# A change to a kernel

A Trainium2 kernel in raw Bass. Each change is traced through the code before it is run; then its result is given, and at the end why.

## The inputs

The reference program's inputs, by name, type and shape:

~~~text
x: float32 [32, 100, 256]
ctx_1024: float32 [32, 361, 256]
L0_xattn_Wq: float32 [256, 256]
L0_xattn_bq: float32 [256]
L0_xattn_Wk: float32 [256, 256]
L0_xattn_bk: float32 [256]
L0_xattn_Wv: float32 [256, 256]
L0_xattn_bv: float32 [256]
L0_xattn_gamma: float32 [256]
L0_xattn_beta: float32 [256]
L0_ffn_ln_g: float32 [256]
L0_ffn_ln_b: float32 [256]
L0_ffn_rW: float32 [256, 8]
L0_ffn_rb: float32 [8]
L0_ffn_W1: float32 [8, 256, 512]
L0_ffn_b1: float32 [8, 512]
L0_ffn_W2: float32 [8, 512, 256]
L0_ffn_b2: float32 [8, 256]
~~~

## The kernel

This version passes the check below. Parts that the changes do not touch are left out, as marked.

~~~python
import concourse.bass as bass
from concourse import mybir
from contextlib import ExitStack
FP32 = mybir.dt.float32
BF16 = mybir.dt.bfloat16
I32 = mybir.dt.int32
U32 = mybir.dt.uint32
ALU = mybir.AluOpType
ACT = mybir.ActivationFunctionType
AXIS = mybir.AxisListType
B, Q, D = 32, 100, 256
KEYS = 361
H, DH = 16, 16
E, HF = 8, 512
EPS = 1e-5
KT = 3
KPAD = KT * 128
LAST = KEYS - 2 * 128
PROD = [0, 0, 0, 1, 1, 2]
QPART = [0, 1, 2, 0, 1, 0]
ROWS = 16 * len(PROD)
MROW = 125
QPAD = 128
G = 4
NG = G * KT
TINY = 1e-30
FIRST = 4
X_LOADS = [slice(0, FIRST), slice(FIRST, 12), slice(12, 22), slice(22, B)]
X_PER = {-1: 10, 0: 5, 1: 5}
X_PARTS = [slice(0, FIRST), slice(FIRST, 12), slice(12, B)]
SCORES_LAG, GUARD_LAG, VALUES_LAG = 4, 5, 7
NT = (2 * B * Q + E * 127) // 128
ROW = D + 2
CH = 16
class Batch:
    def __init__(self, turn, c):
        self.index = turn * 3 + c if c or isinstance(turn, int) else turn * 3
        self.slot = c % 3
        self.turn = turn + c // 3 if c // 3 else turn
        self.known = isinstance(turn, int)
    def valid(self):
        return not self.known or 0 <= self.index < B
class Tile:
    def __init__(self, turn, c):
        self.known = isinstance(turn, int)
        self.base, self.c = turn, c
        self.index = turn * 4 + c if c or self.known else turn * 4
        self.slot = c % 2
        self.ring = c % 4
        self.pair = turn * 2 + c // 2 if c // 2 or self.known else turn * 2
        self.turn = turn + c // 4 if c // 4 else turn
    def later(self, n):
        return Tile(self.base, self.c + n)
def after(eng, sem, value):
    if isinstance(value, int) and value <= 0:
        return
    eng.wait_ge(sem, value)
def lagging(turn, i, s, lag):
    return Batch(turn, i + (s - lag) // NG), (s - lag) % NG
def pipeline(eng, iteration, first=1, last=9):
    for i in range(-3, 3 * first):
        iteration(0, i)
    with eng.Fori(first, last) as turn:
        for r in range(3):
            iteration(turn, r)
    for i in range(3 * last, 35):
        iteration(0, i)
def build(nc, x, ctx_t, wq_t, bq, wk_t, bk, wv_t, bv, gamma, beta, ln_g, ln_b, rw, rb, w1, b1, w2, b2,
          ident_d, route_c, sum_c, zscr, zf_d, odd_d, out):
    es = ExitStack()
    with es:
        def sem(name):
            return es.enter_context(nc.semaphore(name))
        def sb(stack, name, shape, dt=FP32):
            return stack.enter_context(nc.sbuf_tensor(name, shape, dt))
        def pb(stack, name, shape, dt=FP32):
            return stack.enter_context(nc.psum_tensor(name, shape, dt))
        x_all = sb(es, "x_all", [Q, B, D])
        logits = sb(es, "logits", [Q, B, E])
        rw_s = sb(es, "rw_s", [128, 2, E])
        rb_s = sb(es, "rb_s", [Q, E])
        w1_s = sb(es, "w1_s", [128, 2, E, HF])
        ident = sb(es, "ident", [128, 128])
        mean0 = sb(es, "mean0", [Q, B])
        rstd0 = sb(es, "rstd0", [Q, B])
        x_loaded = [sem(f"x_loaded{k}") for k in range(4)]
        k_const, q_const, v_const, tail_const = sem("k_const"), sem("q_const"), sem("v_const"), sem("tail_const")
        ones_loaded = sem("ones_loaded")
        stacks_zeroed = sem("stacks_zeroed")
        w1_loaded = sem("w1_loaded")
        x2_step = sem("x2_step")
        zeros_written = sem("zeros_written")
        memsets, pad_written, ones_written = sem("memsets"), sem("pad_written"), sem("ones_written")
        ln0_step = sem("ln0_step")
        stats0_done = sem("stats0_done")
        x2_stored = sem("x2_stored")
        wt = sb(es, "wt", [Q, 2, B])
        att = ExitStack()
        with att:
            stats0 = sb(att, "stats0", [Q, B, 6])
            ln0 = [sb(att, f"ln0_{k}", [Q, B]) for k in range(4)]
            ct = sb(att, "ct", [128, 3, 2, KPAD])
            wq_s = sb(att, "wq_s", [128, 2, D])
            wk_s = sb(att, "wk_s", [128, 2, D])
            wv_s = sb(att, "wv_s", [128, 2, D])
            bq_s = sb(att, "bq_s", [128, 2])
            bk_s = sb(att, "bk_s", [128, 2])
            bv_s = sb(att, "bv_s", [128, D])
            row_c = [sb(att, f"row_c{k}", [Q, D]) for k in range(4)]
            drow = sb(att, "drow", [Q, D])
            dt_s = sb(att, "dt_s", [128, 2, Q])
            q_part = sb(att, "q_part", [128, 3, 3, 2, QPAD], BF16)
            q_rest = sb(att, "q_rest", [128, 2, Q])
            k_part = sb(att, "k_part", [128, 3, 3, 2, KEYS], BF16)
            zero_rows = sb(att, "zero_rows", [MROW - ROWS, 8 * QPAD], BF16)
            ones_row = sb(att, "ones_row", [128 - MROW, KEYS], BF16)
            k_rest = sb(att, "k_rest", [128, 2, KEYS])
            k_stack = sb(att, "k_stack", [128, 3, H, KEYS], BF16)
            q_stack = sb(att, "q_stack", [128, 3, H, QPAD], BF16)
            v_raw = sb(att, "v_raw", [128, KT * H, DH])
            v_neg = sb(att, "v_neg", [128, KT * H, DH])
            v_aug = sb(att, "v_aug", [128, 3, KT * H, 32])
            negmax = sb(att, "negmax", [Q, H])
            m_part = sb(att, "m_part", [H, 3, Q], BF16)
            m_rest = sb(att, "m_rest", [H, Q])
            p_t = sb(att, "p_t", [128, 4, 4 * Q])
            zt_s = sb(att, "zt_s", [128, G * Q])
            den = sb(att, "den", [Q, H])
            rden = sb(att, "rden", [Q, H])
            zn = sb(att, "zn", [Q, H, DH])
            z_in = sb(att, "z_in", [Q, 3, D])
            u = sb(att, "u", [Q, D])
            y = sb(att, "y", [Q, D])
            t1 = sb(att, "t1", [Q, D])
            nmean = sb(att, "nmean", [Q, 1])
            nb = sb(att, "nb", [Q, 1])
            nb0 = sb(att, "nb0", [Q, B])
            td = sb(att, "td", [Q, D])
            xbeta = sb(att, "xbeta", [Q, D])
# ... lines 140 to 144 left out
            half = sb(att, "half", [Q, 1])
            zf_s = sb(att, "zf_s", [Q, 3, D])
            zft = sb(att, "zft", [128, 2 * Q])
            s_row = [pb(att, f"s_row{k}", [128, 512]) for k in range(2)]
            s_t = [pb(att, f"s_t{k}", [128, 512]) for k in range(2)]
            pj = [pb(att, f"pj{k}", [128, 512]) for k in range(2)]
            zt = pb(att, "zt", [128, 512])
            tr = pb(att, "tr", [128, 512])
            ctx_loaded = [sem(f"ctx_loaded{k}") for k in range(3)]
            k_stacked = [sem(f"k_stacked{k}") for k in range(3)]
            q_stacked = [sem(f"q_stacked{k}") for k in range(3)]
            z_stored = [sem(f"z_stored{k}") for k in range(3)]
            z_loaded = [sem(f"z_loaded{k}") for k in range(3)]
            m_stacked = [sem(f"m_stacked{k}") for k in range(3)]
            d_ready, dt_done, dt_copied = sem("d_ready"), sem("dt_done"), sem("dt_copied")
            q_done, k_done, v_done = sem("q_done"), sem("k_done"), sem("v_done")
            qh_ready, qm_ready, kh_ready, km_ready = sem("qh_ready"), sem("qm_ready"), sem("kh_ready"), sem("km_ready")
            q_rest_ready = sem("q_rest_ready")
            k_rest_ready, low_ready = sem("k_rest_ready"), sem("low_ready")
            v_biased, v_neg_ready, v_ready = sem("v_biased"), sem("v_neg_ready"), sem("v_ready")
            s_row_done, max_done = sem("s_row_done"), sem("max_done")
            mt_done, m_step = sem("mt_done"), sem("m_step")
            s_t_done, exp_done, p_ready, pv_done = sem("s_t_done"), sem("exp_done"), sem("p_ready"), sem("pv_done")
            zt_copied, zrow_done, z_step, tail_step = sem("zt_copied"), sem("zrow_done"), sem("z_step"), sem("tail_step")
            zf_stored = [sem(f"zf_stored{k}") for k in range(3)]
            norm_ready, rstd_ready, pool_step, zf_ready = sem("norm_ready"), sem("rstd_ready"), sem("pool_step"), sem("zf_ready")
            norm_ready_y, u_normalised, norm_ready_t = sem("norm_ready_y"), sem("u_normalised"), sem("norm_ready_t")
            POOL_STEPS = 3
            u_ready, nb_ready = sem("u_ready"), sem("nb_ready")
            rstd0_ready, nb0_ready, td_ready, xbeta_ready = sem("rstd0_ready"), sem("nb0_ready"), sem("td_ready"), sem("xbeta_ready")
            zft_done, zft_copied, logits_done, logits_ready = sem("zft_done"), sem("zft_copied"), sem("logits_done"), sem("logits_ready")
            M_STEPS = 2
            m_high_ready, m_mid_ready = sem("m_high_ready"), sem("m_mid_ready")
            ROW_SLOTS, h = [], 0
            for n in ROW_COUNTS:
                ROW_SLOTS.append(tuple(range(h, h + n)))
                h += n
            STACK_LOADS = 16 * len(PROD)
            Z_STEPS = 3
            blk = att.enter_context(nc.Block())
            @blk.sync
            def _(sp):
                sp.dma_start(wk_s[:], wk_t).then_inc(k_const, 16)
                sp.wait_ge(pad_written, 1)
                sp.dma_start(ct[:, 0, :, 0:KEYS], ctx_t[0]).then_inc(ctx_loaded[0], 16)
                sp.dma_start(bk_s[:], bk).then_inc(k_const, 16)
                sp.dma_start(ct[:, 1, :, 0:KEYS], ctx_t[1]).then_inc(ctx_loaded[1], 16)
                sp.dma_start(wv_s[:], wv_t).then_inc(v_const, 16)
                sp.dma_start(bv_s[:], bv.unsqueeze(0).broadcast_to([128, D])).then_inc(v_const, 16)
                sp.wait_ge(zeros_written, 1)
                sp.dma_start(k_stack[ROWS:MROW].rearrange("r s h k -> r (s h k)").rearrange("r (a n) -> r a n", n=2 * KEYS),
                             zero_rows[:, 0:2 * KEYS].unsqueeze(1).broadcast_to([MROW - ROWS, 3 * H // 2, 2 * KEYS])).then_inc(stacks_zeroed, 16)
                sp.dma_start(q_stack[ROWS:MROW].rearrange("r s h k -> r (s h k)").rearrange("r (a n) -> r a n", n=8 * QPAD),
                             zero_rows[:, 0:8 * QPAD].unsqueeze(1).broadcast_to([MROW - ROWS, 3 * H // 8, 8 * QPAD])).then_inc(stacks_zeroed, 16)
                sp.dma_start(ct[:, 2, :, 0:KEYS], ctx_t[2]).then_inc(ctx_loaded[2], 16)
                sp.wait_ge(pad_written, 2)
                def later_loads():
                    sp.wait_ge(ones_written, 1)
                    sp.dma_start(k_stack[MROW:128].rearrange("r s h k -> r (s h) k"),
                                 ones_row[:].unsqueeze(1).broadcast_to([128 - MROW, 3 * H, KEYS])).then_inc(ones_loaded, 16)
                    for dst, src in zip(row_c, (gamma, beta, ln_g, ln_b)):
                        sp.dma_start(dst[:], src.unsqueeze(0).broadcast_to([Q, D])).then_inc(tail_const, 16)
                    sp.dma_start(rw_s[:], rw.rearrange("(c p) e -> p c e", p=128)).then_inc(tail_const, 16)
                    sp.dma_start(rb_s[:], rb.unsqueeze(0).broadcast_to([Q, E])).then_inc(tail_const, 16)
                def iteration(turn, i):
                    n, w, m, d, f = (Batch(turn, i + k) for k in (4, 2, 1, -1, -3))
                    if f.valid():
                        sp.wait_ge(zf_ready, f.index + 1)
                        sp.dma_start(zf_d[f.index, :, 0:D], zf_s[:, f.slot]).then_inc(zf_stored[f.slot], 16)
                        sp.wait_ge(x2_step, f.index + 1)
                        sp.dma_start(out[f.index], x_all[:, f.index]).then_inc(x2_stored, 16)
                    if n.known and i == -1:
                        later_loads()
                    def load_ctx():
                        after(sp, v_done, 2 * (n.index - 2))
                        sp.dma_start(ct[:, n.slot, :, 0:KEYS], ctx_t[n.index]).then_inc(ctx_loaded[n.slot], 16)
                    if n.valid() and not (n.known and n.index <= 3):
                        load_ctx()
                    if w.valid():
                        sp.wait_ge(low_ready, 2 * w.index + 1)
                        after(sp, s_t_done, NG * w.index - NG * 2)
                        for g, s in enumerate(PROD):
                            sp.dma_start(k_stack[g:ROWS:len(PROD), w.slot].rearrange("r h k -> r (h k)"),
                                         k_part[:, w.slot, s].rearrange("p t k -> p (t k)")).then_inc(k_stacked[w.slot], 16)
                        sp.wait_ge(low_ready, 2 * w.index + 2)
                        for g, s in enumerate(QPART):
                            sp.dma_start(q_stack[g:ROWS:len(PROD), w.slot].rearrange("r h k -> r (h k)"),
                                         q_part[:, w.slot, s].rearrange("p t k -> p (t k)")).then_inc(q_stacked[w.slot], 16)
                    if n.known and n.index == 3:
                        load_ctx()
                    if d.valid():
                        sp.wait_ge(z_step, Z_STEPS * d.index + Z_STEPS)
                        sp.dma_start(zscr[d.slot].rearrange("h q w -> q h w"), zn[:]).then_inc(z_stored[d.slot], 16)
                    if m.valid():
                        sp.wait_ge(m_step, M_STEPS * m.index + M_STEPS)
                        for s in range(3):
                            sp.dma_start(q_stack[MROW + s:MROW + s + 1, m.slot, :, 0:Q], m_part[:, s]).then_inc(m_stacked[m.slot], 16)
                    if d.valid():
                        sp.wait_ge(z_stored[d.slot], 16 * d.turn + 16)
                        rows = zscr[d.slot].rearrange("h q w -> (h q w)").rearrange("(r n) -> r n", n=D)
                        sp.dma_start(z_in[:, d.slot], rows).then_inc(z_loaded[d.slot], 16)
                    if d.known and i >= 35 - E:
                        e = i - (35 - E)
                        sp.dma_start(w1_s[:, :, e, :], w1[e].rearrange("(c p) f -> p c f", p=128)).then_inc(w1_loaded, 16)
                pipeline(sp, iteration, last=9)
                for k in range(3):
                    sp.wait_ge(zf_stored[k], 16 * len(range(k, B, 3)))
            @blk.gpsimd
            def _(pool):
                nc.gpsimd.memset(zero_rows[:], 0.0).then_inc(zeros_written, 1)
                for n, (dst, fill) in enumerate(((half[:], -0.5), (v_aug[:, :, :, DH:32], 0.0), (v_aug[:, :, :, DH:DH + 1], 1.0))):
                    nc.gpsimd.memset(dst, fill).then_inc(memsets, 1)
                    pool.wait_ge(memsets, n + 1)
                g = nc.gpsimd
                def inverse_deviation_x(k):
                    pool.wait_ge(ln0_step, 8 * (k + 1))
                    g.tensor_tensor(rstd0[:, X_PARTS[k]], ln0[0][:, X_PARTS[k]], half[:].broadcast_to([Q, X_PARTS[k].stop - X_PARTS[k].start]), ALU.pow).then_inc(rstd0_ready, 1)
                inverse_deviation_x(0)
                def iteration(turn, i):
                    a, b, e = (Batch(turn, i + k) for k in (3, 1, -2))
                    if a.known and i == 2:
                        for k in range(4):
                            pool.wait_ge(x_loaded[k], 16)
                        pool.wait_ge(tail_const, 16 * 6)
                    def inverse_deviation(k):
                        pool.wait_ge(norm_ready, 6 * e.index + 2 * k + 2)
                        g.tensor_tensor(rstd[:], var[:], half[:], ALU.pow).then_inc(rstd_ready, 1)
                        pool.wait_ge(rstd_ready, 3 * e.index + k + 1)
                        g.tensor_tensor(nb[:], nmean[:], rstd[:], ALU.mult).then_inc(nb_ready, 1)
                    if e.valid():
                        pool.wait_ge(td_ready, e.index + 1)
                        pool.wait_ge(z_loaded[e.slot], 16 * e.turn + 16)
                        g.tensor_tensor(u[:], z_in[:, e.slot, :], td[:], ALU.add).then_inc(u_ready, 1)
                    if e.valid():
                        inverse_deviation(0)
                        g.tensor_tensor(xbeta[:], x_all[:, e.index, :], row_c[1][:], ALU.add).then_inc(xbeta_ready, 1)
                    if e.valid():
                        pool.wait_ge(norm_ready_y, e.index + 1)
                        g.tensor_tensor(y[:], y[:], row_c[0][:], ALU.mult).then_inc(pool_step, 1)
                        pool.wait_ge(xbeta_ready, e.index + 1)
                        pool.wait_ge(pool_step, POOL_STEPS * e.index + 1)
                        g.tensor_tensor(y[:], y[:], xbeta[:], ALU.add).then_inc(pool_step, 1)
                    if e.valid():
                        inverse_deviation(1)
                    if b.valid():
                        after(pool, pv_done, NG * (b.index - 2))
                        pool.wait_ge(v_neg_ready, 2 * b.index + 2)
                        g.tensor_tensor(v_aug[:, b.slot, :, 0:DH], v_pos[:], v_neg[:], ALU.add).then_inc(v_ready, 1)
                    if a.valid():
                        pool.wait_ge(km_ready, a.index + 1)
                        g.tensor_tensor(k_part[:, a.slot, 2], k_rest[:], k_part[:, a.slot, 1], ALU.subtract).then_inc(low_ready, 1)
                    if e.valid():
                        inverse_deviation(2)
                        g.tensor_tensor(x_all[:, e.index, :], y[:], u[:], ALU.add).then_inc(x2_step, 1)
                        pool.wait_ge(norm_ready_t, e.index + 1)
                        g.tensor_tensor(t1[:], t1[:], row_c[2][:], ALU.mult).then_inc(pool_step, 1)
                        pool.wait_ge(pool_step, POOL_STEPS * e.index + 3)
                        after(pool, zft_done, e.index - 2)
                        after(pool, zf_stored[e.slot], 16 * e.turn)
                        g.tensor_tensor(zf_s[:, e.slot], t1[:], row_c[3][:], ALU.add).then_inc(zf_ready, 1)
                    if a.valid():
                        pool.wait_ge(qm_ready, a.index + 1)
                        g.tensor_tensor(q_part[:, a.slot, 2, :, 0:Q], q_rest[:], q_part[:, a.slot, 1, :, 0:Q], ALU.subtract).then_inc(low_ready, 1)
                    if a.known and i in (-3, 1):
                        inverse_deviation_x({-3: 1, 1: 2}[i])
                pipeline(pool, iteration, first=2)
            @blk.tensor
            def _(pe):
                def project(b, item):
                    def earlier(n):
                        return min(b.index + n, B) if b.known else b.index + n
                    if item < 4:
                        t, c = item // 2, item % 2
                        if item == 0:
                            if b.known and b.index == 0:
                                pe.wait_ge(k_const, 32)
                            pe.wait_ge(ctx_loaded[b.slot], 16 * b.turn + 16)
                        if c == 0:
                            if not b.known or b.index >= 2:
                                pe.wait_ge(v_biased, 2 * b.index - 3 + t)
                            elif t == 0:
                                after(pe, k_rest_ready, 2 * b.index)
                            else:
                                after(pe, q_rest_ready, 2 * b.index)
                        last = nc.tensor.matmul(pj[1 - t][:, 0:KEYS], wk_s[:, c, t * 128:t * 128 + 128],
                                                ct[:, b.slot, c, 0:KEYS], start=(c == 0), stop=(c == 1))
                        if c == 1:
                            last.then_inc(k_done, 1)
                    elif item == 4:
                        if b.known and b.index == 0:
                            pe.wait_ge(q_const, 48)
                        pe.wait_ge(d_ready, b.index + 1)
                        pe.wait_ge(k_rest_ready, 2 * b.index + 2)
                        for c in range(2):
                            last = nc.tensor.transpose(pj[0][:, c * Q:c * Q + Q], drow[:, c * 128:c * 128 + 128], ident[0:Q, 0:Q])
                        last.then_inc(dt_done, 1)
                    elif item < 7:
                        t = item - 5
                        if t == 0:
                            pe.wait_ge(dt_copied, b.index + 1)
                        for c in range(2):
                            last = nc.tensor.matmul(pj[0][:, t * Q:t * Q + Q], wq_s[:, c, t * 128:t * 128 + 128],
                                                    dt_s[:, c, :], start=(c == 0), stop=(c == 1))
                        if t == 1:
                            last.then_inc(q_done, 1)
                    else:
                        kt = item - 7
                        if b.known and b.index == 0:
                            pe.wait_ge(v_const, 32)
                        if kt == 0:
                            pe.wait_ge(k_rest_ready, 2 * earlier(2) - 1)
                        elif kt == 2:
                            pe.wait_ge(q_rest_ready, 2 * earlier(2))
                        bank = pj[1 - kt // 2]
                        for c in range(2):
                            last = nc.tensor.matmul(bank[:, kt % 2 * D:kt % 2 * D + D], ct[:, b.slot, c, kt * 128:kt * 128 + 128],
                                                    wv_s[:, c, :], start=(c == 0), stop=(c == 1))
                        if kt > 0:
                            last.then_inc(v_done, 1)
                def score_rows(b, h):
                    if h == 0:
                        pe.wait_ge(q_stacked[b.slot], STACK_LOADS * b.turn + STACK_LOADS)
                        pe.wait_ge(k_stacked[b.slot], STACK_LOADS * b.turn + STACK_LOADS)
                    if h == 0 and b.known and b.index == 0:
                        pe.wait_ge(stacks_zeroed, 32)
                    after(pe, max_done, H * b.index + h - 1)
                    nc.tensor.matmul(s_row[h % 2][:, 0:KEYS], q_stack[0:MROW, b.slot, h, :],
                                     k_stack[0:MROW, b.slot, h, 0:KEYS], start=True, stop=True).then_inc(s_row_done, 1)
                def max_transposed(b, d):
                    pe.wait_ge(max_done, H * b.index + H)
                    if d.valid():
                        pe.wait_ge(z_step, Z_STEPS * (d.index + 1))
                    else:
                        after(pe, m_step, M_STEPS * b.index)
                    nc.tensor.transpose(tr[0:H, 0:Q], negmax[:], ident[0:Q, 0:Q]).then_inc(mt_done, 1)
                def scores(b, g):
                    if g == 0:
                        if b.known and b.index == 0:
                            pe.wait_ge(ones_loaded, 16)
                        pe.wait_ge(m_stacked[b.slot], 48 * b.turn + 48)
                    after(pe, exp_done, NG * b.index + g - 1)
                    kt = g % KT
                    n = LAST if kt == KT - 1 else 128
                    for j in range(4):
                        h = 4 * (g // KT) + j
                        last = nc.tensor.matmul(s_t[g % 2][0:n, j * Q:j * Q + Q], k_stack[:, b.slot, h, kt * 128:kt * 128 + n],
                                                q_stack[:, b.slot, h, 0:Q], start=True, stop=True)
                    last.then_inc(s_t_done, 1)
                def values(b, g):
                    if g == 0:
                        pe.wait_ge(v_ready, b.index + 1)
                        after(pe, zt_copied, b.index)
                    pe.wait_ge(p_ready, NG * b.index + g + 1)
                    kt, grp = g % KT, g // KT
                    n = LAST if kt == KT - 1 else 128
                    for j in range(4):
                        last = nc.tensor.matmul(zt[32 * j:32 * j + 32, grp * Q:grp * Q + Q], v_aug[0:n, b.slot, kt * H + 4 * grp + j, :],
                                                p_t[0:n, g % 4, j * Q:j * Q + Q], start=(kt == 0), stop=(kt == KT - 1))
                    last.then_inc(pv_done, 1)
                def z_rows(d, c, f):
                    pe.wait_ge(zt_copied, d.index + 1)
                    if f.valid():
                        pe.wait_ge(logits_ready, f.index + 1)
                    else:
                        pe.wait_ge(m_step, M_STEPS * (c.index + 1))
                    for grp in range(G):
                        last = nc.tensor.transpose(tr[0:Q, grp * 128:grp * 128 + 128], zt_s[:, grp * Q:grp * Q + Q], ident[:])
                    last.then_inc(zrow_done, 1)
                def zf_transposed(f, c, d):
                    pe.wait_ge(zf_ready, f.index + 1)
                    if c.valid():
                        pe.wait_ge(m_step, M_STEPS * (c.index + 1))
                    else:
                        after(pe, z_step, Z_STEPS * min(d.index, B))
                        after(pe, logits_ready, f.index)
                        pe.wait_ge(m_step, M_STEPS * B)
# ... lines 421 to 431 left out
                def iteration(turn, i):
                    a, b, c, d, f = (Batch(turn, i + k) for k in (3, 1, 0, -1, -3))
                    for s in range(NG):
                        n, g = lagging(turn, i, s, SCORES_LAG)
                        if n.valid():
                            scores(n, g)
                        heads = ROW_SLOTS[s] if b.valid() else ()
                        for h in heads:
                            score_rows(b, h)
                        for item in PROJECTIONS.get(s, ()):
                            r = b if item >= 7 else a
                            if r.valid():
                                project(r, item)
                        if d.valid() and s == Z_SLOTS[1]:
                            z_rows(d, c, f)
                        if f.valid() and s == F_SLOTS[0]:
                            zf_transposed(f, c, d)
                        if f.valid() and s == F_SLOTS[2]:
                            router(f)
                        n, g = lagging(turn, i, s, VALUES_LAG)
                        if n.valid():
                            values(n, g)
                        if b.valid() and s == MAX_SLOT:
                            max_transposed(b, d)
                pipeline(pe, iteration)
            @blk.scalar
            def _(act):
                def copy_parts(a, item):
                    if item == 0:
                        act.wait_ge(dt_done, a.index + 1)
                        after(act, q_done, a.index)
                        nc.scalar.activation(dt_s[:, :, :].rearrange("p c k -> p (c k)"), pj[0][:, 0:2 * Q], ACT.Copy).then_inc(dt_copied, 1)
                    elif item == 1:
                        act.wait_ge(q_done, a.index + 1)
                        after(act, q_stacked[a.slot], STACK_LOADS * a.turn)
                        for t in range(2):
                            nc.scalar.activation(q_part[:, a.slot, 0, t, 0:Q], pj[0][:, t * Q:t * Q + Q], ACT.Identity,
                                                 bias=bq_s[:, t:t + 1]).then_inc(qh_ready, 1)
                    elif item < 4:
                        t = item - 2
                        act.wait_ge(k_done, 2 * a.index + 1 + t)
                        if t == 0:
                            after(act, k_stacked[a.slot], STACK_LOADS * a.turn)
                        nc.scalar.activation(k_part[:, a.slot, 0, t, :], pj[1 - t][:, 0:KEYS], ACT.Identity,
                                             bias=bk_s[:, t:t + 1]).then_inc(kh_ready, 1)
                    elif item == 4:
                        act.wait_ge(q_rest_ready, 2 * a.index + 2)
                        nc.scalar.activation(q_part[:, a.slot, 1, :, 0:Q], q_rest[:], ACT.Copy).then_inc(qm_ready, 1)
                    elif item == 5:
                        act.wait_ge(k_rest_ready, 2 * a.index + 2)
                        nc.scalar.activation(k_part[:, a.slot, 1], k_rest[:], ACT.Copy).then_inc(km_ready, 1)
                def normalised(b, dst, ready):
                    nc.scalar.activation(dst[:], x_all[:, b.index, :], ACT.Identity, bias=nb0[:, bass.ds(b.index, 1)],
                                         scale=rstd0[:, bass.ds(b.index, 1)]).then_inc(ready, 1)
                def apply_norm(b, nth):
                    act.wait_ge(nb_ready, 3 * b.index + nth + 1)
                    dst, src, ready = ((y, u, norm_ready_y), (u, y, u_normalised), (t1, u, norm_ready_t))[nth]
                    nc.scalar.activation(dst[:], src[:], ACT.Identity, bias=nb[:], scale=rstd[:]).then_inc(ready, 1)
                def exponentials(b, g):
                    act.wait_ge(s_t_done, NG * b.index + g + 1)
                    after(act, pv_done, NG * b.index + g - 3)
                    n = LAST if g % KT == KT - 1 else 128
                    nc.scalar.activation(p_t[0:n, g % 4, :], s_t[g % 2][0:n, 0:4 * Q], ACT.Exp).then_inc(exp_done, 1)
                xv = x.rearrange("b q d -> q b d")
                act.dma_start(x_all[:, X_LOADS[0], :], xv[:, X_LOADS[0], :]).then_inc(x_loaded[0], 16)
                act.dma_start(ident[:], ident_d).then_inc(q_const, 16)
                act.dma_start(wq_s[:], wq_t).then_inc(q_const, 16)
                act.dma_start(bq_s[:], bq).then_inc(q_const, 16)
                for k in range(1, 4):
                    act.dma_start(x_all[:, X_LOADS[k], :], xv[:, X_LOADS[k], :]).then_inc(x_loaded[k], 16)
                act.wait_ge(k_const, 32)
                def iteration(turn, i):
                    a, b, d, e, f = (Batch(turn, i + k) for k in (3, 1, -1, -2, -3))
                    if a.known and i == -3:
                        act.wait_ge(q_const, 48)
                    if a.known and i in (1, 2):
                        act.wait_ge(nb0_ready, i + 1)
                    for s in range(NG):
                        if a.valid() and s == (5 if a.known and a.index == 0 else X_SLOTS[0]):
                            if a.known and a.index == 0:
                                act.wait_ge(nb0_ready, 1)
                            normalised(a, drow, d_ready)
                        n, g = lagging(turn, i, s, SCORES_LAG)
                        if n.valid():
                            exponentials(n, g)
                        if d.valid() and s == Z_SLOTS[0]:
                            act.wait_ge(pv_done, NG * d.index + NG)
                            after(act, zrow_done, d.index)
                            nc.scalar.activation(zt_s[:], zt[:, 0:G * Q], ACT.Copy).then_inc(zt_copied, 1)
                        if f.valid() and s == F_SLOTS[1]:
                            act.wait_ge(zft_done, f.index + 1)
                            nc.scalar.activation(zft[:], tr[:, 0:2 * Q], ACT.Copy).then_inc(zft_copied, 1)
                        if a.valid():
                            for item in ACT_ITEMS.get(s, ()):
                                copy_parts(a, item)
                        if d.valid() and s == X_SLOTS[1]:
                            normalised(d, td, td_ready)
                        if e.valid() and s in NORM_SLOTS:
                            apply_norm(e, NORM_SLOTS.index(s))
                        if b.valid() and s == MAX_STEPS[0]:
                            act.wait_ge(mt_done, b.index + 1)
                            p = Batch(turn, i)
                            if p.valid():
                                act.wait_ge(m_stacked[p.slot], 48 * p.turn + 48)
                            nc.scalar.activation(m_part[:, 0], tr[0:H, 0:Q], ACT.Copy).then_inc(m_high_ready, 1)
                        if b.valid() and s == MAX_STEPS[2]:
                            act.wait_ge(m_step, M_STEPS * b.index + 1)
                            nc.scalar.activation(m_part[:, 1], m_rest[:], ACT.Copy).then_inc(m_mid_ready, 1)
                pipeline(act, iteration)
            @blk.vector
            def _(dve):
                v = nc.vector
                v.memset(ct[:, :, :, KEYS:KPAD], 0.0).then_inc(pad_written, 1)
                v.memset(ones_row[:], 1.0).then_inc(ones_written, 1)
                v.memset(q_part[:, :, :, :, Q:QPAD].rearrange("p a s t k -> p (a s t) k"), 0.0).then_inc(pad_written, 1)
                count = [0]
                def step0(ins):
                    count[0] += 1
                    ins.then_inc(ln0_step, 1)
                    dve.wait_ge(ln0_step, count[0])
                def x_sums(batches):
                    for b in batches:
                        v.bn_stats(stats0[:, b, :], x_all[:, b, :]).then_inc(stats0_done, 1)
                def x_variance(k):
                    part = X_PARTS[k]
                    dve.wait_ge(stats0_done, part.stop)
                    me, mo = stats0[:, part, 1], stats0[:, part, 4]
                    l0, l1, l2 = (t[:, part] for t in ln0[0:3])
# ... lines 560 to 567 left out
                def x_offset(k):
                    part = X_PARTS[k]
                    dve.wait_ge(rstd0_ready, k + 1)
                    v.scalar_tensor_tensor(nb0[:, part], mean0[:, part], -1.0, rstd0[:, part], ALU.mult, ALU.mult).then_inc(nb0_ready, 1)
                dve.wait_ge(x_loaded[0], 16)
                x_sums(range(B)[X_LOADS[0]])
                def projections(a, item):
                    if item == 1:
# ... lines 576 to 580 left out
                    elif item < 4:
                        t = item - 2
                        dve.wait_ge(kh_ready, 2 * a.index + 1 + t)
                        after(dve, low_ready, 2 * a.index - 1)
                        v.scalar_tensor_tensor(k_rest[:, t], pj[1 - t][:, 0:KEYS], bk_s[:, t:t + 1], k_part[:, a.slot, 0, t, :],
                                               ALU.add, ALU.subtract).then_inc(k_rest_ready, 1)
                    elif item == 4:
                        dve.wait_ge(v_done, 2 * a.index + 1)
                        bias2 = bv_s[:, :].unsqueeze(1).broadcast_to([128, 2, D])
                        v.tensor_tensor(v_raw[:, 0:2 * H, :].rearrange("p (t h) d -> p t (h d)", t=2), pj[1][:, :].rearrange("p (t n) -> p t n", t=2),
                                        bias2, ALU.add).then_inc(v_biased, 1)
# ... lines 592 to 600 left out
                def row_max(b, h):
                    dve.wait_ge(s_row_done, H * b.index + h + 1)
                    if h == 0:
                        after(dve, mt_done, b.index)
                    v.tensor_reduce(negmax[:, h:h + 1], s_row[h % 2][0:Q, 0:KEYS], AXIS.X, ALU.max, negate=True).then_inc(max_done, 1)
                def max_rest(b):
                    dve.wait_ge(m_high_ready, b.index + 1)
                    v.tensor_tensor(m_rest[:], tr[0:H, 0:Q], m_part[:, 0], ALU.subtract).then_inc(m_step, 1)
                def max_low(b):
                    dve.wait_ge(m_mid_ready, b.index + 1)
                    v.tensor_tensor(m_part[:, 2], m_rest[:], m_part[:, 1], ALU.subtract).then_inc(m_step, 1)
                def guard(b, g):
                    dve.wait_ge(exp_done, NG * b.index + g + 1)
                    n = LAST if g % KT == KT - 1 else 128
                    v.tensor_scalar(p_t[0:n, g % 4, :], p_t[0:n, g % 4, :], 0.0, None, ALU.max).then_inc(p_ready, 1)
                heads = tr[0:Q, :].rearrange("q (h w) -> q h w", w=32)
                def z_denominator(b):
                    dve.wait_ge(zrow_done, b.index + 1)
                    v.tensor_scalar(den[:], heads[:, :, DH], TINY, None, ALU.max).then_inc(z_step, 1)
                def z_reciprocal(b):
                    dve.wait_ge(z_step, Z_STEPS * b.index + 1)
                    v.reciprocal(rden[:], den[:]).then_inc(z_step, 1)
                def z_normalised(b):
                    dve.wait_ge(z_step, Z_STEPS * b.index + 2)
                    p = Batch(b.turn, b.slot - 1) if not b.known else Batch(0, b.index - 1)
                    if p.valid():
                        dve.wait_ge(z_stored[p.slot], 16 * p.turn + 16)
                    v.tensor_tensor(zn[:], heads[:, :, 0:DH], rden[:].unsqueeze(2).broadcast_to([Q, H, DH]),
                                    ALU.mult).then_inc(z_step, 1)
                def statistics(b, nth):
# ... lines 631 to 637 left out
                def aggregate(b, nth):
                    dve.wait_ge(tail_step, TAIL * b.index + 2 * nth + 1)
                    v.tensor_copy(var[:], st6[:, 1:2])
                    v.bn_aggr(mv[:], st6[:]).then_inc(tail_step, 1)
                def mean_and_variance(b, nth):
                    dve.wait_ge(tail_step, TAIL * b.index + 2 * nth + 2)
                    v.tensor_scalar(nmean[:], mv[:, 0:1], -1.0, None, ALU.mult).then_inc(norm_ready, 1)
                    v.tensor_scalar(var[:], mv[:, 1:2], EPS, None, ALU.add).then_inc(norm_ready, 1)
                TAIL = 6
                def add_logits(b):
                    dve.wait_ge(logits_done, b.index + 1)
                    v.tensor_tensor(logits[:, b.index, :], tr[0:Q, 256:256 + E], rb_s[:], ALU.add).then_inc(logits_ready, 1)
                def iteration(turn, i):
                    a, b, d, e, f = (Batch(turn, i + k) for k in (3, 1, -1, -2, -3))
                    for s in range(NG):
                        n, g = lagging(turn, i, s, GUARD_LAG)
                        if n.valid():
                            guard(n, g)
                        nth = TAIL_SLOTS.index(s - 1) if e.valid() and s - 1 in TAIL_SLOTS[0:2] else None
                        if nth is not None:
                            aggregate(e, nth)
                        heads_now = ROW_SLOTS[s] if b.valid() else ()
                        for h in heads_now[:1]:
                            row_max(b, h)
                        if nth is not None:
                            mean_and_variance(e, nth)
                        for h in heads_now[1:]:
                            row_max(b, h)
                        if a.known and i == -3 and s == 5:
                            x_offset(0)
                        if a.known and i in (-1, 0, 1) and s < X_PER[i]:
                            b0 = 12 + sum(X_PER[j] for j in range(-1, i)) + s
                            for k in (2, 3):
                                if b0 == X_LOADS[k].start:
                                    dve.wait_ge(x_loaded[k], 16)
                            x_sums(range(b0, b0 + 1))
                        r = b if DVE_ITEMS.get(s, 0) >= 4 else a
                        if r.valid() and s in DVE_ITEMS:
                            projections(r, DVE_ITEMS[s])
                        if a.known and i == -3 and s == 4:
                            x_variance(0)
                        if e.valid() and s in TAIL_SLOTS:
                            statistics(e, TAIL_SLOTS.index(s))
                        if f.valid() and s == F_SLOTS[3]:
                            add_logits(f)
                        ends_here = e.valid() and s == TAIL_SLOTS[2]
                        if d.valid() and s == Z_SLOTS[2]:
                            z_denominator(d)
                        if ends_here:
                            aggregate(e, 2)
                        if d.valid() and s == Z_SLOTS[2]:
                            z_reciprocal(d)
                        if ends_here:
                            mean_and_variance(e, 2)
                        if d.valid() and s == Z_SLOTS[2]:
                            z_normalised(d)
                        if b.valid() and s == MAX_STEPS[1]:
                            max_rest(b)
                        if b.valid() and s == MAX_STEPS[3]:
                            max_low(b)
                    if a.known and i == -3:
                        dve.wait_ge(x_loaded[1], 16)
                        x_sums(range(B)[X_LOADS[1]])
                        x_variance(1)
                    if a.known and i == -2:
                        x_offset(1)
                    if a.known and i == 1:
                        x_variance(2)
                        x_offset(2)
                pipeline(dve, iteration)
        ffn = ExitStack()
        with ffn:
# ... lines 710 to 765 left out
            def _(sp):
# ... lines 767 to 770 left out
                sp.dma_start(b1_s[:], b1).then_inc(w2_loaded, 16)
                sp.dma_start(b2_s[:], b2.unsqueeze(0).broadcast_to([128, E, D])).then_inc(w2_loaded, 16)
                sp.wait_ge(zeros_ready, 1)
                sp.dma_start(odd_d.rearrange("b q d -> (b q d)").rearrange("(p r n) -> p r n", p=128, n=640),
                             zeros[:].unsqueeze(1).broadcast_to([128, B * Q * D // (128 * 640), 640])).then_inc(odd_zeroed, 16)
                sp.wait_ge(gates_ready, 2)
                sp.dma_start(zf_d[:, :, D:ROW].rearrange("b q c -> q b c"), wq2[:]).then_inc(gates_stored, 16)
# ... lines 778 to 802 left out
                def rows_transposed(k):
                    pe.wait_ge(gathered[k.ring], 16 * k.turn + 16)
                    after(pe, zgt_copied, k.index)
                    for c in range(2):
                        last = nc.tensor.transpose(p_zt[:, c * 128:c * 128 + 128], zg[:, k.ring, c * 128:c * 128 + 128], ident[:])
                    last.then_inc(zgt_done, 1)
                def expert(k):
                    return pe.value_load(te_i[0:1, bass.ds(k.index, 1)], min_val=0, max_val=E - 1)
# ... lines 811 to 827 left out
                def step(k):
                    if not k.known or k.index + 2 < NT:
                        rows_transposed(k.later(2))
                    if not k.known or k.index + 1 < NT:
                        up(k.later(1))
                    down(k, expert(k))
# ... lines 834 to 846 left out
                def up(k):
                    act.wait_ge(zgt_done, k.index + 1)
                    after(act, up_done, k.index - 1)
                    nc.scalar.activation(zgt[:, k.slot], p_zt[:, 0:256], ACT.Copy).then_inc(zgt_copied, 1)
# ... lines 851 to 857 left out
                def step(k):
                    if not k.known or k.index + 2 < NT:
                        up(k.later(2))
                    if not k.known or k.index + 1 < NT:
                        gelu(k.later(1))
# ... lines 863 to 867 left out
            def _(pool):
                for m in range(2 * B // CH):
                    pool.wait_ge(tile_hot_ready, m + 1)
                    number = lanes[:, m * CH:m * CH + CH].unsqueeze(2).broadcast_to([Q, CH, NT])
                    nc.gpsimd.tensor_tensor(picked[:, m % 2, :, 0, :], tile_hot[:, m % 2], number, ALU.mult).then_inc(number_ready, 1)
                gathers = [pool.alloc_register(f"gathers{k}") for k in range(2)]
# ... lines 874 to 879 left out
                def gather(k):
                    pool.wait_ge(idx_g_ready, k.index + 1 if k.known else gathers[k.slot])
                    pool.reg_add(gathers[1 - k.slot], gathers[k.slot], 1)
                    pool.indirect_dma_start(zg[:, k.ring, :], None, zf_rows, bass.IndirectOffsetOnAxis(idx_g[:, k.ring:k.ring + 1], 0),
                                            bounds_check=B * Q - 1).then_inc(gathered[k.ring], 16)
# ... lines 885 to 907 left out
            def _(dve):
                v = nc.vector
                n = [0]
                def step(ins):
                    n[0] += 1
                    ins.then_inc(route_step, 1)
                    dve.wait_ge(route_step, n[0])
                def over_e(t):
                    return t.unsqueeze(2).broadcast_to([Q, B, E])
                v.memset(zeros[:], 0.0).then_inc(zeros_ready, 1)
                revb = rev.unsqueeze(1).broadcast_to([Q, B, E])
                step(v.tensor_reduce(col[0][:], logits[:], AXIS.X, ALU.max))
                step(v.tensor_tensor(big[1][:], logits[:], over_e(col[0][:]), ALU.subtract))
# ... lines 921 to 950 left out
                count = cum[at][:, 15 + B, :]
                step(v.tensor_tensor(over[:], count.unsqueeze(2).broadcast_to([Q, E, B]), steps.unsqueeze(1).broadcast_to([Q, E, B]), ALU.is_gt))
                step(v.tensor_reduce(ends[0][:, 4:], over[:], AXIS.X, ALU.add))
                en = 0
# ... lines 955 to 957 left out
                step(v.tensor_scalar(first[:], ends[en][:, 3:3 + E], 128.0, None, ALU.mult))
                step(v.tensor_tensor(past[:], lanes[:, 0:NT].unsqueeze(2).broadcast_to([Q, NT, E]),
                                     ends[en][:, 4:].unsqueeze(1).broadcast_to([Q, NT, E]), ALU.is_ge))
                step(v.tensor_reduce(te[:], past[:], AXIS.X, ALU.add))
                step(v.tensor_scalar(te_i[:], te[:], float(E - 1), None, ALU.min))
                step(v.tensor_tensor(big[1][:], cum[at][:, 15:15 + B, :], first[:].unsqueeze(1).broadcast_to([Q, B, E]), ALU.add))
                step(v.tensor_tensor(big[1][:].rearrange("q b e -> q (b e)"), p_r[0:Q, 0:B * E], big[1][:].rearrange("q b e -> q (b e)"), ALU.add))
                for c in range(2):
# ... lines 966 to 972 left out
                for m in range(2 * B // CH):
                    c, b0, h = m * CH // B, m * CH % B, m % 2
                    def part(t, w):
                        return t[:, c, b0:b0 + CH].unsqueeze(2).broadcast_to([Q, CH, w])
                    if m >= 2:
                        dve.wait_ge(picked_done, m - 1)
                    v.tensor_tensor(tile_hot[:, h], lanes[:, 0:NT].unsqueeze(1).broadcast_to([Q, CH, NT]), part(tile_of, NT), ALU.is_equal).then_inc(tile_hot_ready, 1)
                    v.tensor_tensor(lane_hot[:, h], lanes.unsqueeze(1).broadcast_to([Q, CH, 128]), part(lane, 128), ALU.is_equal).then_inc(lane_hot_ready, 1)
                dve.wait_ge(picked_done, 2 * B // CH)
                step(v.tensor_copy(idx_t[0][:], p_y[0][:, 0:NT]))
# ... lines 983 to 991 left out
                def to_gather(k):
                    v.tensor_scalar(idx_g[:, k.ring:k.ring + 1], idx_t[0][:, bass.ds(k.index, 1)], 0.0, None, ALU.add).then_inc(idx_g_ready, 1)
                def gating(k):
                    dve.wait_ge(zgt_done, k.index + 1)
                    v.tensor_tensor(zg[:, k.ring, D + 1:D + 2], zg[:, k.ring, D + 1:D + 2], zg[:, k.ring, D:D + 1], ALU.subtract).then_inc(gate_ready, 1)
                    dve.wait_ge(gate_ready, 2 * k.index + 1)
                    v.tensor_scalar(gate[:, k.ring:k.ring + 1], second[:, bass.ds(k.index, 1)], zg[:, k.ring, D + 1:D + 2], zg[:, k.ring, D:D + 1],
                                    ALU.mult, ALU.add).then_inc(gate_ready, 1)
                def weights(k):
                    e = dve.value_load(te_i[0:1, bass.ds(k.index, 1)], min_val=0, max_val=E - 1)
                    after(dve, up_done, k.index - 1)
                    v.tensor_scalar(w1_k[:, k.slot], w1_s[:, :, bass.ds(e, 1), :].rearrange("p c e f -> p c (e f)"), 0.0, None, ALU.add).then_inc(w1_copied, 1)
                    after(dve, gelu_done, 4 * (k.index - 1))
                    v.tensor_scalar(b1_k[:, k.slot], b1_s[:, bass.ds(e, 1), :].rearrange("p e f -> p (e f)"), 0.0, None, ALU.add).then_inc(b1_ready, 1)
# ... lines 1006 to 1033 left out
TAIL_SLOTS = (2, 6, 9)
NORM_SLOTS = (4, 8, 11)
MAX_SLOT = 10
MAX_STEPS = (10, 10, 10, 11)
Z_SLOTS = (6, 8, 9)
F_SLOTS = (3, 4, 5, 6)
X_SLOTS = (0, 8)
PROJECTIONS = {0: (7,), 1: (8,), 2: (9,), 3: (0, 1), 4: (2, 3), 6: (4,), 7: (5,), 8: (6,)}
ACT_ITEMS = {3: (2,), 4: (3,), 6: (0, 5), 8: (1,), 10: (4,)}
DVE_ITEMS = {2: 4, 3: 5, 4: 2, 5: 3, 6: 6, 9: 1}
ROW_COUNTS = (0, 2, 2, 2, 2, 2, 2, 2, 2, 0, 0, 0)
def kernel(**inputs):
# ... lines 1046 to 1048 left out
    def lay(w):
        return np.ascontiguousarray(np.asarray(w).T.reshape(2, 128, D).transpose(1, 0, 2))
# ... lines 1051 to 1053 left out
    arrays = {
        "x": p["x"],
        "ctx_t": np.ascontiguousarray(ctx.transpose(0, 2, 1).reshape(B, 2, 128, KEYS).transpose(0, 2, 1, 3)),
        "wq_t": lay(p["xattn_Wq"][order]), "bq": p["xattn_bq"][order].reshape(2, 128).T,
        "wk_t": lay(p["xattn_Wk"][order]), "bk": p["xattn_bk"][order].reshape(2, 128).T,
# ... lines 1059 to 1063 left out
        "route_c": np.concatenate([np.tile(np.concatenate([np.arange(E, 0, -1), 128 * np.arange(B), np.arange(128)]), (Q, 1)),
# ... lines 1065 to 1068 left out
    args = {k: nc.dram_tensor("in_" + k, a.shape, mybir.dt.from_np(a.dtype), kind="ExternalInput").ap() for k, a in arrays.items()}
    args["zscr"] = nc.dram_tensor("zscr", [3, H, Q, DH], FP32, kind="Internal").ap()
    args["zf_d"] = nc.dram_tensor("zf_d", [B, Q, ROW], FP32, kind="Internal").ap()
    args["odd_d"] = nc.dram_tensor("odd_d", [B, Q, D], FP32, kind="Internal").ap()
    args["out"] = nc.dram_tensor("out_x", [B, Q, D], FP32, kind="ExternalOutput").ap()
# ... lines 1074 to 1077 left out
~~~

## The check

Each version is built for the chip and then run in the instruction-level simulator with its race detector on. The run must end, and the outputs must be finite and agree with the reference within bounds. A version can fail by a data race, a semaphore race, a deadlock, NaN or inf, wrong values, a read of memory that it has not written, or a refusal by the build. The simulator fills memory that was never written with NaN and refuses most reads of bytes that still belong to an earlier tile.

## Change 1, to the kernel above

~~~diff
--- before.py
+++ after.py
@@ -26,7 +26,7 @@
 TINY = 1e-30
 FIRST = 4
 X_LOADS = [slice(0, FIRST), slice(FIRST, 12), slice(12, 22), slice(22, B)]
-X_PER = {-1: 10, 0: 5, 1: 5}
+X_PER = {-1: 0, 0: 10, 1: 10}
 X_PARTS = [slice(0, FIRST), slice(FIRST, 12), slice(12, B)]
 SCORES_LAG, GUARD_LAG, VALUES_LAG = 4, 5, 7
 NT = (2 * B * Q + E * 127) // 128
@@ -192,13 +192,16 @@
                 sp.dma_start(wv_s[:], wv_t).then_inc(v_const, 16)
                 sp.dma_start(bv_s[:], bv.unsqueeze(0).broadcast_to([128, D])).then_inc(v_const, 16)
                 sp.wait_ge(zeros_written, 1)
-                sp.dma_start(k_stack[ROWS:MROW].rearrange("r s h k -> r (s h k)").rearrange("r (a n) -> r a n", n=2 * KEYS),
-                             zero_rows[:, 0:2 * KEYS].unsqueeze(1).broadcast_to([MROW - ROWS, 3 * H // 2, 2 * KEYS])).then_inc(stacks_zeroed, 16)
+                def zero_keys(slots):
+                    stack = k_stack[ROWS:MROW, slots].rearrange("r s h k -> r (s h k)").rearrange("r (a n) -> r a n", n=2 * KEYS)
+                    sp.dma_start(stack, zero_rows[:, 0:2 * KEYS].unsqueeze(1).broadcast_to([MROW - ROWS, stack.shape[1], 2 * KEYS])).then_inc(stacks_zeroed, 16)
+                zero_keys(slice(0, 1))
                 sp.dma_start(q_stack[ROWS:MROW].rearrange("r s h k -> r (s h k)").rearrange("r (a n) -> r a n", n=8 * QPAD),
                              zero_rows[:, 0:8 * QPAD].unsqueeze(1).broadcast_to([MROW - ROWS, 3 * H // 8, 8 * QPAD])).then_inc(stacks_zeroed, 16)
                 sp.dma_start(ct[:, 2, :, 0:KEYS], ctx_t[2]).then_inc(ctx_loaded[2], 16)
                 sp.wait_ge(pad_written, 2)
                 def later_loads():
+                    zero_keys(slice(1, 3))
                     sp.wait_ge(ones_written, 1)
                     sp.dma_start(k_stack[MROW:128].rearrange("r s h k -> r (s h) k"),
                                  ones_row[:].unsqueeze(1).broadcast_to([128 - MROW, 3 * H, KEYS])).then_inc(ones_loaded, 16)
@@ -365,8 +368,8 @@
                     if h == 0:
                         pe.wait_ge(q_stacked[b.slot], STACK_LOADS * b.turn + STACK_LOADS)
                         pe.wait_ge(k_stacked[b.slot], STACK_LOADS * b.turn + STACK_LOADS)
-                    if h == 0 and b.known and b.index == 0:
-                        pe.wait_ge(stacks_zeroed, 32)
+                    if h == 0 and b.known and b.index < 2:
+                        pe.wait_ge(stacks_zeroed, (32, 48)[b.index])
                     after(pe, max_done, H * b.index + h - 1)
                     nc.tensor.matmul(s_row[h % 2][:, 0:KEYS], q_stack[0:MROW, b.slot, h, :],
                                      k_stack[0:MROW, b.slot, h, 0:KEYS], start=True, stop=True).then_inc(s_row_done, 1)
@@ -497,8 +500,7 @@
                 act.dma_start(ident[:], ident_d).then_inc(q_const, 16)
                 act.dma_start(wq_s[:], wq_t).then_inc(q_const, 16)
                 act.dma_start(bq_s[:], bq).then_inc(q_const, 16)
-                for k in range(1, 4):
-                    act.dma_start(x_all[:, X_LOADS[k], :], xv[:, X_LOADS[k], :]).then_inc(x_loaded[k], 16)
+                act.dma_start(x_all[:, X_LOADS[1], :], xv[:, X_LOADS[1], :]).then_inc(x_loaded[1], 16)
                 act.wait_ge(k_const, 32)
                 def iteration(turn, i):
                     a, b, d, e, f = (Batch(turn, i + k) for k in (3, 1, -1, -2, -3))
@@ -506,6 +508,9 @@
                         act.wait_ge(q_const, 48)
                     if a.known and i in (1, 2):
                         act.wait_ge(nb0_ready, i + 1)
+                    if a.known and i == -1:
+                        for k in (2, 3):
+                            act.dma_start(x_all[:, X_LOADS[k], :], xv[:, X_LOADS[k], :]).then_inc(x_loaded[k], 16)
                     for s in range(NG):
                         if a.valid() and s == (5 if a.known and a.index == 0 else X_SLOTS[0]):
                             if a.known and a.index == 0:
~~~

### Trace

1. The hunks, in the diff's order.
   - `X_PER` becomes `{-1: 0, 0: 10, 1: 10}`. It sets which trips of the vector engine run `x_sums` for batches 12 to 31 (`x_all`, `stats0`, `stats0_done`, `x_loaded[2..3]`).
   - The single zero fill of `k_stack[96:125]` becomes `zero_keys(slots)`, called first for slot 0. Each call adds 16 to `stacks_zeroed`. The `q_stack` fill stays and adds 16.
   - `later_loads` now begins with `zero_keys(slice(1, 3))`, a third DMA on `stacks_zeroed`.
   - `score_rows` waits for `stacks_zeroed` at 32 for batch 0 and at 48 for batch 1.
   - The scalar queue issues only `X_LOADS[1]` up front after the constants. `X_LOADS[2]` and `X_LOADS[3]` move to the start of its trip i = -1.

2. `X_PER`. The guard is `a.known and i in (-1, 0, 1) and s < X_PER[i]`, with `b0 = 12 + sum(X_PER[j] for j in range(-1, i)) + s`.
   - At i = -1 nothing runs.
   - At i = 0 the sum is 0, so s = 0..9 gives b0 = 12..21.
   - At i = 1 the sum is 10, so s = 0..9 gives b0 = 22..31.

   All 20 batches are covered once. NG is 12, so s reaches 9. `pipeline(dve, iteration)` has first = 1, so i = -3..2 is unrolled with a known turn. `X_LOADS[2].start` is 12 and `X_LOADS[3].start` is 22, so both `dve.wait_ge(x_loaded[k], 16)` lines are hit just before the first read of their slice.

3. Does `x_variance(2)` still see all sums? It runs after the slot loop of i = 1 and waits `stats0_done` for `part.stop` = 32. The counts are 4 (start), 8 (end of i = -3), 10 (i = 0) and 10 (i = 1), which make 32. Its inner lines are partly left out, but they are unchanged and follow that wait. Covered.

4. Is there a cycle through the moved loads? The vector engine at i = 0 needs `x_loaded[2]`, which is issued by the scalar engine on entry to i = -1.
   - To get there the scalar engine passes i = -3 and i = -2. These need `nb0_ready` 1, from `x_offset(0)` at i = -3, s = 5, along with the projection traffic of batches 0 and 1.
   - The vector engine's i = -3 waits only for `x_loaded[0]` and `x_loaded[1]`, both issued up front.
   - The scalar engine's `nb0_ready` 2 wait at i = 1 is met by `x_offset(1)` at the end of the vector engine's i = -2.
   - Its wait for 3 at i = 2 is met by `x_offset(2)` at the end of i = 1, after Pool's `inverse_deviation_x(2)` at the end of Pool's i = 1.

   None of these needs a later trip of the waiting engine, so this part does not deadlock.

5. Readers of `x_all[:, 12:]`. Pool waits for all four `x_loaded` at i = 2, before its first valid e (i + k with k = -2, so e = 0). The scalar engine's `normalised(a, ...)` reaches batch 12 at i = 9, long after its `nb0_ready` 3 wait, which transitively follows `x_loaded[2]` and `x_loaded[3]`. The DMA destinations have no earlier accessor. The moved loads close.

6. Shapes of `zero_keys`. `k_stack[96:125, 0:1]` flattens to 1 × 16 × 361 = 5776 elements per partition, which is 8 × 722. Slots 1 and 2 give 11552 = 16 × 722. The source is `zero_rows[:, 0:722]`, 29 partitions, broadcast to [29, 8, 722] or [29, 16, 722]; `zero_rows` is 1024 wide. Slots in one partition are contiguous, so the grouping is a plain view. Partitions come from dim 0 only. The fills together write 24 × 722 = 17328 elements per row, as before. The descriptor count is far below 65,535. Legal.

7. Who writes the bytes before the reads of slots 1 and 2? Batch 1 reads slot 1 at the matrix engine's i = 0, after `stacks_zeroed` 48, the total of all three DMAs. Batch 2 reads slot 2 later on the same engine. `scores` reads all 128 rows of a slot only after `score_rows` of that batch. The `k_stacked` loads go to rows 0 to 95 and the ones to rows 125 to 127, so no bytes overlap. `zeros_written` was waited on by the sync queue before any fill. Wait 48 is sound.

8. Now batch 0's wait: `pe.wait_ge(stacks_zeroed, 32)`. Three DMAs of 16 add to this semaphore: fill A (`k_stack` slot 0), fill B (`q_stack`) and fill C (`k_stack` slots 1 and 2). The matrix engine needs A and B. Could C supply part of the 32? C is issued in `later_loads` on the sync queue's trip i = -1. Between B and C the sync queue passes these waits:
   - `pad_written` 2, from a vector memset;
   - at i = -2, for w = batch 0, `low_ready` 1 and 2, from Pool subtractions. `after(sp, s_t_done, ...)` has a value of -24 and is skipped.

   None waits on `stacks_zeroed`, nor on anything that follows it.

9. Does the matrix engine's wait hold C back by another route? `score_rows(0, 0)` runs on its trip i = -1 (b = 0), slot 1. C would have to follow that wait. The sync queue's i = -1 calls `later_loads()` before any wait: f = -4 is invalid, so the first branch is skipped. `low_ready` 2 comes from Pool's i = -3, from `qm_ready` of batch 0, which precedes the matrix engine's trip i = -1. So C can be in flight before, at, or after the moment that wait is evaluated.

10. Does issuing on one queue order the completions? The Trainium skill's DMA page says that completion is not FIFO per issuing engine, that data descriptors carry no barrier, and that two DMAs in flight sharing a semaphore let a later one's increments fill an earlier one's count. It asks for one semaphore per in-flight transfer.

    The shapes sharpen this. A and C have an outer size of 29, a prime, so by the page's rule each uses one engine and the issuing sequencer writes the other 15 increments at once. With A and B unfinished, C alone can raise the count by 15 immediately. B's outer dim is also 29. The states 15 + 15 + 15 = 45 and then 32 are reached before any data lands: the 32 can be met by increments that prove nothing about A or B.

11. Do the preceding waits `q_stacked[0]` and `k_stacked[0]` at 96 repair it? Those DMAs were issued after A and B on the same queue, but they write other partitions and count on other semaphores. Their completion is not ordered with A's by the page's rule. Before the change the total on `stacks_zeroed` was 32, so the 32 wait meant every increment. Now 32 of 48 is a partial count with three unordered contributors.

12. Weighing. The x-load move, the view shapes and the 48 wait hold up. The fault is the 32 wait: A, B and C all increment `stacks_zeroed` with no order between C's increment and the matrix engine's wait. That is first met at batch 0's first `score_rows`, on any schedule that a detector examines by ordering rather than by luck. A data race on `k_stack` slot 0 or `q_stack` rows 96 to 124 would be its consequence. The forecast is a semaphore race, with some doubt in case the detector treats one queue's DMAs as ordered.

Verdict before the run: it fails with a semaphore race (chance of passing: 14 in 100).

### Result

The version failed with a semaphore race.

~~~text
SemaphoreRace: PE (I-1197) waits for semaphore $109 stacks_zeroed >= 32, which can be met by SP (I-60) (incremented it to 16), SP (I-61) (incremented it to 32) and also by SP (I-61) (incremented it to 32), SP (I-78) (incremented it to 48): on hardware the wait may pass after either.
~~~

## Trying a fix

Step 12 found this: the message's SP I-60, I-61 and I-78 are its fills A, B and C. Batch 0's wait for 32 on `stacks_zeroed` can count B and C instead of A and B. C needs a semaphore of its own, awaited by batch 1.

~~~diff
--- before.py
+++ after.py
@@ -88,4 +88,5 @@
         ones_loaded = sem("ones_loaded")
         stacks_zeroed = sem("stacks_zeroed")
+        later_keys_zeroed = sem("later_keys_zeroed")
         w1_loaded = sem("w1_loaded")
         x2_step = sem("x2_step")
@@ -193,8 +194,8 @@
                 sp.dma_start(bv_s[:], bv.unsqueeze(0).broadcast_to([128, D])).then_inc(v_const, 16)
                 sp.wait_ge(zeros_written, 1)
-                def zero_keys(slots):
+                def zero_keys(slots, done):
                     stack = k_stack[ROWS:MROW, slots].rearrange("r s h k -> r (s h k)").rearrange("r (a n) -> r a n", n=2 * KEYS)
-                    sp.dma_start(stack, zero_rows[:, 0:2 * KEYS].unsqueeze(1).broadcast_to([MROW - ROWS, stack.shape[1], 2 * KEYS])).then_inc(stacks_zeroed, 16)
-                zero_keys(slice(0, 1))
+                    sp.dma_start(stack, zero_rows[:, 0:2 * KEYS].unsqueeze(1).broadcast_to([MROW - ROWS, stack.shape[1], 2 * KEYS])).then_inc(done, 16)
+                zero_keys(slice(0, 1), stacks_zeroed)
                 sp.dma_start(q_stack[ROWS:MROW].rearrange("r s h k -> r (s h k)").rearrange("r (a n) -> r a n", n=8 * QPAD),
                              zero_rows[:, 0:8 * QPAD].unsqueeze(1).broadcast_to([MROW - ROWS, 3 * H // 8, 8 * QPAD])).then_inc(stacks_zeroed, 16)
@@ -202,5 +203,5 @@
                 sp.wait_ge(pad_written, 2)
                 def later_loads():
-                    zero_keys(slice(1, 3))
+                    zero_keys(slice(1, 3), later_keys_zeroed)
                     sp.wait_ge(ones_written, 1)
                     sp.dma_start(k_stack[MROW:128].rearrange("r s h k -> r (s h) k"),
@@ -369,6 +370,8 @@
                         pe.wait_ge(q_stacked[b.slot], STACK_LOADS * b.turn + STACK_LOADS)
                         pe.wait_ge(k_stacked[b.slot], STACK_LOADS * b.turn + STACK_LOADS)
-                    if h == 0 and b.known and b.index < 2:
-                        pe.wait_ge(stacks_zeroed, (32, 48)[b.index])
+                    if h == 0 and b.known and b.index == 0:
+                        pe.wait_ge(stacks_zeroed, 32)
+                    if h == 0 and b.known and b.index == 1:
+                        pe.wait_ge(later_keys_zeroed, 16)
                     after(pe, max_done, H * b.index + h - 1)
                     nc.tensor.matmul(s_row[h % 2][:, 0:KEYS], q_stack[0:MROW, b.slot, h, :],
~~~

`stacks_zeroed` then ends at 32, so batch 0's wait counts every increment of A and B. `later_keys_zeroed` ends at 16 with C alone, and batch 1 waits for all of it before slot 1 is read; slot 2 is read later on the same engine. One more semaphore is taken, which should fit. The moved x loads keep a semaphore each. The remaining risk is a fault there that the first message hid. Chance of passing: 91 in 100.

The patched version passed the check.

The pass confirms the cause and shows that the extra semaphore fits and that the first message hid no second fault that the check reports; the patched version was not run on a chip. The patch cures the fault: both waits now need the whole total of their semaphore. It adds no wait and gives up neither the split of the fill nor the moved x loads. The printed lines show no other place to mend.

## Why change 1 failed

For DMA increments, a wait for part of a shared total is sound only where increments it does not count are ordered after the wait or after those it counts. That rule is behind the message; the Trainium skill's DMA page adds that completion is not FIFO per issuing engine. Before the change two fills made up the whole total of 32, so no other set could meet the wait.

Harm on a chip is not shown. By the page an outer dim of 29 gives one engine, so 15 of 16 increments come at once and 32 can be reached early. By the same page that one engine is also among the 16 of the later `k_stacked` loads, whose increments land after its earlier writes, and the matrix engine waits for those loads first.

The trace in hindsight. Steps 8 to 10 decided it: three increments, nothing between the fills that waits on `stacks_zeroed`, and no completion order on one queue.

Step 4 is false as worded: "waits only for `x_loaded[0]` and `x_loaded[1]`". The vector engine's i = -3 also waits for `kh_ready`, and for `rstd0_ready` in `x_offset(0)`; `x_loaded[0]` is waited for before the trips. None of these is a moved load, so its conclusion stands, and the patched version keeps the moved loads.

Step 11 is too strong where it says that the `k_stacked` loads are not ordered with A. By the page a semaphore increment lands only after every earlier write of its SDMA engine, and the single engine of A and B is among the 16 that those loads use. For the same reason the data race that step 12 names as the consequence is not shown on a chip. The partial count of 32 out of 48, which is what the detector reports, remains.

The result settles the doubt in step 12: the detector does not take the increments of these three fills as ordered, although one queue issues them. Step 3 leaned on partly unseen `x_variance` lines, which the change leaves alone.

To carry over. When a DMA is split or added and a later part increments a semaphore that is already waited on, check whether an earlier wait is now below the total of increments that may be in flight. If it is, order the later part's increments after that wait or after the increments that it counts, or give the later part its own semaphore, since issue order on a queue does not order completions.
